# A change to a kernel

A Trainium2 kernel in raw Bass. Each change is traced through the code before it is run; then its result is given, and at the end why.

## The inputs

From the reference program:

~~~python
kernel_name = 'mk_conv_seq_d1_conv_nchw256_r4_8e952e'
~~~

The reference program's inputs, by name, type and shape:

~~~text
x: float32 [32, 64, 16, 16]
L0_conv_dw0_w: float32 [64, 1, 3, 3]
L0_conv_dw0_s: float32 [64]
L0_conv_dw0_b: float32 [64]
L0_conv_f0_w1: float32 [128, 64, 1, 1]
L0_conv_f0_s1: float32 [128]
L0_conv_f0_b1: float32 [128]
L0_conv_f0_w2: float32 [64, 128, 1, 1]
L0_conv_f0_s2: float32 [64]
L0_conv_f0_b2: float32 [64]
L0_conv_wq: float32 [64, 64]
L0_conv_wkv: float32 [128, 64]
L0_conv_pos: float32 [1, 49, 64]
L0_conv_scale_p: float32 [1, 1, 64]
L0_conv_dwc_w: float32 [16, 1, 5, 5]
L0_conv_dwc_b: float32 [16]
L0_conv_proj_w: float32 [64, 64]
L0_conv_proj_b: float32 [64]
L0_conv_dw1_w: float32 [64, 1, 3, 3]
L0_conv_dw1_s: float32 [64]
L0_conv_dw1_b: float32 [64]
L0_conv_f1_w1: float32 [128, 64, 1, 1]
L0_conv_f1_s1: float32 [128]
L0_conv_f1_b1: float32 [128]
L0_conv_f1_w2: float32 [64, 128, 1, 1]
L0_conv_f1_s2: float32 [64]
L0_conv_f1_b2: float32 [64]
~~~

## The kernel

This version passes the check below. Parts that the changes do not touch are left out, as marked.

~~~python
from contextlib import ExitStack
import numpy as np
# ... lines 3 to 9 stand in the diff
B, C, HW, HID = 32, 64, 16, 128
NH, HD, WR = 4, 16, 7
PX = HW * HW
NG = 8
GP = 2
GC = GP * PX
TOK = WR * HW
NT = 5
NS = 2 * NT
TC = 2 * C
GAP = PX + HW
RING = 3
# ... lines 22 to 31 stand in the diff
    for name, n in table:
        out[name] = (at, at + n)
        at += n
    return out, at
CCOL, CTOT = columns(CONSTS)
FCOL, FTOT = columns(FIRST)
WCOL, WTOT = columns(WEIGHTS)
def shape_constants():
    c = np.zeros((128, CTOT), np.float32)
    def put(name):
        a, b = CCOL[name]
        return c[:, a:b]
    put("ident")[:] = np.eye(128)
    tok = np.arange(128)
    band_ok = tok < TOK
    wx = np.minimum(tok % HW // WR, 2)
    n_band = tok // HW * WR + tok % HW - WR * wx
    pair, low = tok // 64, tok % 64
    bot_ok = low >= 32
    n_bot = (low // HW - 2) * WR + tok % HW - WR * wx
    same = wx[:, None] == wx[None]
    put("mask_band")[:] = same & band_ok[:, None] & band_ok[None]
    put("mask_bot")[:] = same & bot_ok[:, None] & bot_ok[None] & (pair[:, None] == pair[None])
    put("head_mask")[:] = (tok[:, None] % C // HD) == np.arange(NH)[None]
    put("win_band")[:] = (wx[:, None] == np.arange(3)[None]) & band_ok[:, None]
    for j in range(2):
# ... lines 58 to 69 stand in the diff
    for y_out in range(WR):
        for x_out in range(HW):
            for dy in range(5):
# ... lines 73 to 77 left out
class Count:
    def __init__(self, sem):
        self.sem, self.n = sem, 0
    def mark(self, ins):
        ins.then_inc(self.sem, 1)
        self.n += 1
        return self.n
def window_block_kernel(nc, x, first, weights, consts, matrix, x3_out, out):
    x_v = x.rearrange("(g i) (e c) h w -> g c (i e) (h w)", i=2 * GP, e=2)
    out_v = out.rearrange("(g j a) c h w -> g (a c) j (h w)", j=GP, a=2)
    with ExitStack() as ctx:
        def sb(name, *shape, dt=F32):
            return ctx.enter_context(nc.sbuf_tensor(name, list(shape), dt))
        def sem(name):
            return ctx.enter_context(nc.semaphore(name))
        ps = ctx.enter_context(nc.psum_tensor("ps", [128, 8 * 512], F32))
        def bank(k, n=1):
            return ps[:, 512 * k:512 * (k + n)]
        P_DW, P_H, P_QK, P_V = 0, 1, 3, 6
        cst = sb("cst", 128, CTOT)
        wts = sb("wts", 128, WTOT)
        fst = sb("fst", 128, FTOT)
        def cc(name, p=128):
            a, b = CCOL[name]
            return cst[0:p, a:b]
        def ww(name, p=128):
            a, b = WCOL[name]
            return wts[0:p, a:b]
        def ff(name, p=128):
            a, b = FCOL[name]
            return fst[0:p, a:b]
# ... lines 109 to 118 left out
        wqk = sb("wqk_bd", 128, 4, C)
        projc = sb("projc", 128, 1)
        sp = sb("sp", 128, 8, C)
        inv = sb("inv", 128, C)
        etile = sb("etile", 128, C)
# ... lines 124 to 132 stand in the diff
        t3 = sb("t3", 128, 2, NS, TC)
        s6 = sb("s6", 128, NS, TC)
        half2 = sb("half2", 128, 2 * NS, C // 2)
        nrm = sb("nrm", 128, 4, 20)
        foc = sb("foc", 128, 2, 20)
        kf = sb("kf", 128, NS, C)
# ... lines 139 to 145 left out
        qt = sb("qt", 128, GP, PX)
        y = sb("y", 128, NG, GC)
        tband = sb("tband", TOK, HD, TOK)
# ... lines 149 to 155 stand in the diff
        h_ps, h_ready, f_ps, res_ready = sem("h_ps"), sem("h_ready"), sem("f_ps"), sem("res_ready")
        qk_ps, v_ps, tq_ready, kraw_ready, tk_ready = sem("qk_ps"), sem("v_ps"), sem("tq_ready"), sem("kraw_ready"), sem("tk_ready")
        half2_ready, half6_ready = sem("half2_ready"), sem("half6_ready")
        sq_ready, t3_ready, s6_ready = sem("sq_ready"), sem("t3_ready"), sem("s6_ready")
        ratio_ready, foc_ready, kf_ready = sem("ratio_ready"), sem("foc_ready"), sem("kf_ready")
        v_ready, vm_ready = sem("v_ready"), sem("vm_ready")
        kv_ps, kv_ready, ks_ps, prod_ready, q2_ready = sem("kv_ps"), sem("kv_ready"), sem("ks_ps"), sem("prod_ready"), sem("q2_ready")
        qt_ps, qt_ready, y_ps, y_ready = sem("qt_ps"), sem("qt_ready"), sem("y_ps"), sem("y_ready")
# ... lines 164 to 194 stand in the diff
        def taps_of(m, tile, dx):
            v = xr[:, m % RING, :, 0:PX]
            v = v.rearrange("p (j t) n -> p t j n", j=GP) if m < NG else v.rearrange("p (t j) n -> p t j n", j=GP)
            v = v[:, tile].rearrange("p j (h w) -> p j h w", w=HW)
            return v[:, :, :, max(dx, 0):HW + min(dx, 0)]
        @block.sync
# ... lines 201 to 210 stand in the diff
                eng.dma_start(at[64:96, :, 0:PX - HW], x_v[m][:, :, HW:PX]).then_inc(xr_in[m % RING], 16)
            def spread(m):
                g = m - NG
                eng.wait_ge(x3_ready, g + 1)
                eng.wait_ge(dw_ps, m - RING + 1)
                eng.dma_start(x3_out[g], x3[:, g % 2, :, :].rearrange("p j n -> p (j n)")).then_inc(x3_stored, 16)
                eng.wait_ge(x3_stored, 16 * (g + 1))
                at = xr[:, m % RING, :, :].rearrange("p (t j) n -> p t (j n)", j=GP)
                n = GP * GAP
                src = x3_out[g].rearrange("(t c) n -> c t n", c=32)
                eng.dma_start(at[32:64], src).then_inc(xr_in[m % RING], 16)
                eng.dma_start(at[0:32, :, HW:n], src[:, :, 0:n - HW]).then_inc(xr_in[m % RING], 16)
                eng.dma_start(at[64:96, :, 0:n - HW], src[:, :, HW:n]).then_inc(xr_in[m % RING], 16)
# ... lines 224 to 238 stand in the diff
        def _(eng):
            eng.memset(x3[:, :, :, PX:GAP], 0.0).then_inc(zeroed, 1)
            eng.memset(wqk[:, :, :], 0.0).then_inc(zeroed, 1)
            eng.wait_ge(c_in, 16)
            def cubes(g):
# ... lines 244 to 247 left out
                eng.tensor_tensor(t3[:, g % 2, :, :], sq[:, :, :], tqk[:, g % 2, :, :], ALU.mult).then_inc(t3_ready, 1)
            def halves2(g):
# ... lines 250 to 253 left out
                eng.tensor_tensor(half2[:, :, :], halves[:, :, 0:C // 2], halves[:, :, C // 2:C], ALU.add).then_inc(half2_ready, 1)
# ... lines 255 to 258 left out
            def mask_band(g):
# ... lines 260 to 262 left out
                for w in range(3):
                    last = eng.tensor_scalar(vmb[:, w, :, :], vband[:, g, :, :], cc("win_band")[:, w:w + 1], 0.0,
                                             ALU.mult, ALU.add)
                last.then_inc(vm_ready, 1)
            def mask_bot(g):
                eng.wait_ge(v_ready, 2 * (g + 1))
                if g >= 1:
                    eng.wait_ge(kv_ps, g)
                for w in range(6):
                    last = eng.tensor_scalar(vmt[:, w, :, :], vbot[:, g, :, :], cc("win_bot")[:, w:w + 1], 0.0,
                                             ALU.mult, ALU.add)
                last.then_inc(vm_ready, 1)
            for g in range(NG):
                cubes(g)
                halves2(g)
                halves6(g)
                mask_bot(g)
# ... lines 280 to 286 stand in the diff
                if m >= 2:
                    eng.wait_ge(res_ready, m - 1)
                eng.activation(x1[:, m % 2, :], dw_bank(m), ACT.Identity, bias=ff(f"dw{s}b")).then_inc(x1_ready, 1)
            def hidden(m):
                s = m // NG
                for a in range(2):
                    eng.wait_ge(h_ps, 2 * m + a + 1)
                    if m >= 2 and a == 0:
                        eng.wait_ge(f_ps, m - 1)
                    eng.activation(hid[:, m % 2, a, :], bank(P_H + a), ACT.Relu,
                                   bias=ff(f"f{s}b1")).then_inc(h_ready, 1)
            def take_v(g):
                eng.wait_ge(v_ps, g + 1)
                src = ps[:, 512 * P_V:512 * P_V + 1024].rearrange("p (a n) -> p a n", a=2)
                eng.activation(vband[:, g, :, :].rearrange("p (t a) c -> p a t c", a=2),
                               src[:, :, 0:4 * C].rearrange("p a (t c) -> p a t c", c=C), ACT.Copy).then_inc(v_ready, 1)
                eng.activation(vbot[:, g, :, :], src[:, :, 4 * C:5 * C], ACT.Copy).then_inc(v_ready, 1)
            def squares(g):
                eng.wait_ge(tq_ready, g + 1)
                eng.wait_ge(tk_ready, g + 1)
                if g >= 1:
                    eng.wait_ge(ratio_ready, g)
                eng.activation(sq[:, :, :], tqk[:, g % 2, :, :], ACT.Square).then_inc(sq_ready, 1)
            def sixth(g):
                eng.wait_ge(t3_ready, g + 1)
                if g >= 1:
                    eng.wait_ge(ratio_ready, g)
                eng.activation(s6[:, :, :], t3[:, g % 2, :, :], ACT.Square).then_inc(s6_ready, 1)
            def ratio(g):
                eng.wait_ge(ratio_ready, g + 1)
                eng.activation(foc[:, g % 2, :], nrm[:, 3, :], ACT.Sqrt).then_inc(foc_ready, 1)
            def take_qt(g):
                eng.wait_ge(qt_ps, g + 1)
                eng.activation(qt[:, :, :], bank(P_V).rearrange("p (j n) -> p j n", j=GP), ACT.Copy).then_inc(qt_ready, 1)
            def take_kv(g):
                eng.wait_ge(kv_ps, g + 1)
                if g >= 1:
                    eng.wait_ge(y_ps, g)
                src = ps[:, 512 * P_QK:512 * P_QK + 1536].rearrange("p (k n) -> p k n", k=3)[:, :, 0:384]
                for h in range(NH):
                    last = eng.activation(kv[:, :, :].rearrange("p (k s) c -> p k (s c)", k=3)[:, :, h:384:NH],
                                          src[:, :, h:384:NH], ACT.Copy, scale=cc("head_mask")[:, h:h + 1])
                last.then_inc(kv_ready, 1)
            def take_y(g):
                eng.wait_ge(y_ps, g + 1)
                eng.activation(y[:, g, :], bank(P_V + 1), ACT.Copy).then_inc(y_ready, 1)
            def take_fm(c):
                eng.wait_ge(fm_ps, c + 1)
                half, part = chunk(c)
                if part < 4:
                    src = bank(FM_BANK[c])[0:TOK].rearrange("p (d s h) -> p s d h", d=4, h=NH)
                    dst = fmband[:, 32 * half:32 * half + 32, 16 * part:16 * part + 16]
                else:
# ... lines 340 to 392 stand in the diff
                        last = eng.matmul(dst[:, :, max(-dx, 0):HW - max(dx, 0)], dwst[:, s, tile % 2, dx + 1, :],
                                          taps_of(m, tile, dx), start=(dx == 0), stop=(dx == 1))
                last.then_inc(dw_ps, 1)
            def ffn1(m):
                s = m // NG
# ... lines 398 to 409 stand in the diff
            def ffn2(m):
                s = m // NG
                for a in range(2):
                    eng.wait_ge(h_ready, 2 * m + a + 1)
                    last = eng.matmul(dw_bank(m)[64 * a:64 * a + 64], w2t[:, s, :], hid[:, m % 2, a, :], start=True, stop=True)
                last.then_inc(f_ps, 1)
# ... lines 416 to 422 stand in the diff
                for t in range(4):
                    at = PX * (t % 2) + TOK * (t // 2)
                    for a in range(2):
                        p = slice(64 * a, 64 * a + 64)
                        o = 512 * (P_QK + a) + TC * t
                        eng.matmul(ps[:, o:o + TC], x2[p, g, at:at + 128], wqk[p, 2 * a:2 * a + 2, :],
                                   start=True, stop=True)
                for j in range(GP):
                    at, o = PX * j + PX - 64, 512 * (P_QK + 2)
                    last = eng.matmul(ps[64 * j:64 * j + 64, o:o + 2 * TC], x2[:, g, at:at + 64],
# ... lines 433 to 442 stand in the diff
                    at = PX * (t % 2) + TOK * (t // 2)
                    for a in range(2):
                        p = slice(64 * a, 64 * a + 64)
                        o = 512 * (P_V + a) + C * t
                        eng.matmul(ps[:, o:o + C], x2[p, g, at:at + 128], ww("wv")[p], start=True, stop=True)
                for j in range(GP):
                    at = PX * j + PX - 64
                    for a in range(2):
                        p = slice(64 * a, 64 * a + 64)
                        o = 512 * (P_V + a) + 4 * C
                        last = eng.matmul(ps[64 * j:64 * j + 64, o:o + C], x2[p, g, at:at + 64], ww("wv")[p],
                                          start=True, stop=True)
                last.then_inc(v_ps, 1)
            def key_value(g):
                eng.wait_ge(kf_ready, g + 1)
                eng.wait_ge(vm_ready, 2 * (g + 1))
                if g + 1 < NG:
                    eng.wait_ge(kraw_ready, g + 2)
                    eng.wait_ge(tq_ready, g + 2)
                for t in range(4):
                    b, j = divmod(t, 2)
# ... lines 464 to 467 left out
                for a in range(2):
                    o = 512 * (P_QK + 2)
                    last = eng.matmul(ps[64 * a:64 * a + 64, o:o + 384], kf[:, 8 + a, :],
                                      vmt[:, :, a, :], start=True, stop=True)
# ... lines 472 to 490 stand in the diff
                v = bank(P_V).rearrange("p (j n) -> p j n", j=GP)
                eng.transpose(v[:, :, PX - 64:PX], q2[:, 8:10, :].rearrange("p s c -> p (s c)"), ident)
                for t in range(4):
                    b, j = divmod(t, 2)
                    last = eng.transpose(v[:, j, TOK * b:TOK * b + TOK], q2[0:TOK, 2 * t:2 * t + 2, :].rearrange("p s c -> p (s c)"), cc("ident", TOK)[:, 0:TOK])
                last.then_inc(qt_ps, 1)
            def attend(g):
                eng.wait_ge(kv_ready, g + 1)
                eng.wait_ge(qt_ready, g + 1)
                for j in range(GP):
                    for wy in range(3):
                        for wx in range(3):
                            slot = (6 * j + 3 * wy + wx if wy < 2 else 12 + 3 * j + wx)
                            ry, rx = slice(WR * wy, min(WR * wy + WR, HW)), slice(WR * wx, min(WR * wx + WR, HW))
                            for a in range(2):
# ... lines 506 to 509 left out
                                last = eng.matmul(dst, kv[p, slot, :], src, start=True, stop=True)
                last.then_inc(y_ps, 1)
            def window_conv(c):
# ... lines 513 to 516 left out
                if same:
                    eng.wait_ge(fm_ready, same[-1] + 1)
                eng.wait_ge(v_ready, 8 * (half + 1))
                gs = slice(4 * half, 4 * half + 4)
                out_ps = bank(FM_BANK[c])
                if part < 4:
                    for d in range(4):
                        dc = 4 * part + d
                        last = eng.matmul(out_ps[0:TOK, 128 * d:128 * d + 128], tband[:, dc, :],
                                          vband[0:TOK, gs, :, NH * dc:NH * dc + NH].rearrange("p g s h -> p (g s) h"),
                                          start=True, stop=True)
                else:
                    for dc in range(HD):
                        for p in (slice(32, 64), slice(96, 128)):
                            last = eng.matmul(out_ps[p, 32 * dc:32 * dc + 32], tbot[p, dc, :],
                                              vbot[p, gs, :, NH * dc:NH * dc + NH].rearrange("p g s h -> p (g s) h"),
# ... lines 533 to 540 stand in the diff
                eng.transpose(v[:, :, PX - 64:PX], fmbot[:, 2 * g:2 * g + 2, :].rearrange("p s c -> p (s c)"), ident)
                for t in range(4):
                    b, j = divmod(t, 2)
                    s = 8 * g + 2 * t
                    last = eng.transpose(v[:, j, TOK * b:TOK * b + TOK],
                                         fmband[:, s:s + 2, :].rearrange("p s c -> p (s c)"), cc("ident", TOK)[:, 0:TOK])
                last.then_inc(tp_ps, 1)
            def project(g):
                eng.wait_ge(ysum_ready, g + 1)
                if g >= 1:
# ... lines 551 to 599 stand in the diff
            def link(ins):
                eng.wait_ge(dve_step, step.mark(ins))
            def spread_taps(s):
                link(eng.tensor_tensor(dwr[:, s, :, :], ff(f"dw{s}w", 96).rearrange("p (e x) -> p e x", e=2),
# ... lines 604 to 609 left out
            def residual(m):
                s, g = divmod(m, NG)
                eng.wait_ge(f_ps, m + 1)
                eng.wait_ge(x1_ready, m + 1)
                dst = x2[:, g, :] if s == 0 else y[:, g, :]
                eng.scalar_tensor_tensor(dst, dw_bank(m), ff(f"f{s}b2"), x1[:, m % 2, :], ALU.add, ALU.add)\
                   .then_inc(res_ready, 1)
            def qk_src():
                return ps[:, 512 * P_QK:512 * P_QK + NS * TC].rearrange("p (s n) -> p s n", s=NS)
            def q_t(g):
                eng.wait_ge(qk_ps, g + 1)
                if g >= 2:
                    eng.wait_ge(t3_ready, g - 1)
                eng.scalar_tensor_tensor(tqk[:, g % 2, :, 0:C], qk_src()[:, :, 0:C], 0.0,
                                         etile[:, :].unsqueeze(1).broadcast_to([128, NS, C]), ALU.max, ALU.add)\
                   .then_inc(tq_ready, 1)
            def k_raw(g):
                eng.wait_ge(qk_ps, g + 1)
                if g >= 1:
                    eng.wait_ge(tk_ready, g)
                eng.tensor_tensor(kraw[:, :, :], qk_src()[:, :, C:TC], pose[:, :, :], ALU.add).then_inc(kraw_ready, 1)
            def k_t(g):
                eng.wait_ge(kraw_ready, g + 1)
                if g >= 2:
                    eng.wait_ge(t3_ready, g - 1)
                    eng.wait_ge(sq_ready, g - 1)
                eng.scalar_tensor_tensor(tqk[:, g % 2, :, C:TC], kraw[:, :, :], 0.0,
                                         etile[:, :].unsqueeze(1).broadcast_to([128, NS, C]), ALU.max, ALU.add)\
                   .then_inc(tk_ready, 1)
            def norm2(g):
                eng.wait_ge(half2_ready, g + 1)
                step.mark(eng.tensor_reduce(nrm[:, 0, :], half2[:, :, :], AX_X, ALU.add))
            def norm6(g):
                eng.wait_ge(half6_ready, g + 1)
                link(eng.tensor_reduce(nrm[:, 1, :], s6[:, :, :].rearrange("p s (k c) -> p (s k) c", c=C)[:, :, 0:C // 2], AX_X, ALU.add))
                link(eng.reciprocal(nrm[:, 2, :], nrm[:, 1, :]))
                eng.tensor_tensor(nrm[:, 3, :], nrm[:, 0, :], nrm[:, 2, :], ALU.mult).then_inc(ratio_ready, 1)
            def ratio_of(g, qk, n):
                f = foc[:, g % 2, :].rearrange("p (s k) -> p s k", k=2)[:, :, qk]
                return f.unsqueeze(2).broadcast_to([128, NS, n])
            def k_focus(g):
# ... lines 651 to 657 stand in the diff
                eng.tensor_tensor(q2[:, :, :], ps[:, o:o + NS * C].rearrange("p (s c) -> p s c", s=NS),
                                  t3[:, g % 2, :, 0:C], ALU.mult).then_inc(prod_ready, 1)
            def q_scale(g):
# ... lines 661 to 670 left out
            def q_final(g):
# ... lines 672 to 679 left out
                eng.tensor_tensor(q2[:, 8:10, :].rearrange("p s (h c) -> p s h c", c=HD),
                                  t3[:, g % 2, 8:10, 0:C].rearrange("p s (h c) -> p s h c", c=HD),
                                  r[:, 32:40, :].rearrange("p (s h) c -> p s h c", h=NH), ALU.mult).then_inc(q2_ready, 1)
            def add_fm(g):
                eng.wait_ge(tp_ps, g + 1)
                eng.wait_ge(y_ready, g + 1)
                eng.tensor_tensor(y[:, g, :], y[:, g, :], turn_bank(g), ALU.add).then_inc(ysum_ready, 1)
            def attended(g):
                m = NG + g
# ... lines 689 to 696 stand in the diff
            eng.memset(xr[0:32, :, :, 0:HW], 0.0).then_inc(xr_zero, 1)
            eng.memset(xr[64:96, :, :, PX - HW:PX], 0.0).then_inc(xr_zero, 1)
            def scale_ffn(s):
                eng.tensor_tensor(w1t[:, s, :], ww(f"w1_{s}"), ww(f"f{s}s1"), ALU.mult)
# ... lines 701 to 710 stand in the diff
            link(eng.tensor_scalar(sp[:, 5, :], sp[:, 2, :], 1.0, None, ALU.subtract))
            link(eng.tensor_scalar(sp[:, 6, :], sp[:, 5, :], 0.0, None, ALU.is_equal))
# ... lines 713 to 735 stand in the diff
            link(eng.tensor_tensor(kpad[:, 3, :], kpad[:, 2, :], kpad[:, 2, :], ALU.mult))
            link(eng.tensor_reduce(kpn[:, 0:1], kpad[:, 3, :], AX_X, ALU.add))
            link(eng.tensor_tensor(kpad[:, 4, :], kpad[:, 2, :], kpad[:, 3, :], ALU.mult))
            link(eng.tensor_tensor(kpad[:, 3, :], kpad[:, 4, :], kpad[:, 4, :], ALU.mult))
# ... lines 740 to 792 stand in the diff
    f = {k.replace("L0_conv_", ""): np.ascontiguousarray(v) for k, v in inputs.items()}
    dt = f["x"].dtype
    consts, tokens = shape_constants()
    order = np.arange(C).reshape(NH, HD).T.ravel()
    w, first = np.zeros((128, WTOT), dt), np.zeros((128, FTOT), dt)
    def put(name, value, times=1):
        a, b = WCOL[name] if name in WCOL else FCOL[name]
        value = value.reshape(value.shape[0], -1)
        for k in range(times):
            n = value.shape[0]
            (w if name in WCOL else first)[n * k:n * k + n, a:a + value.shape[1]] = value
# ... lines 804 to 822 left out
    proj = np.zeros((2, C, 2, C), dt)
# ... lines 824 to 834 left out
~~~

## The check

Each version is built for the chip and then run in the instruction-level simulator with its race detector on. The run must end, and the outputs must be finite and agree with the reference within bounds. A version can fail by a data race, a semaphore race, a deadlock, NaN or inf, wrong values, a read of memory that it has not written, or a refusal by the build. The simulator fills memory that was never written with NaN and refuses most reads of bytes that still belong to an earlier tile.

## Change 1, to the kernel above

~~~diff
--- before.py
+++ after.py
@@ -3,7 +3,6 @@
 import concourse.bass as bass
 from concourse import mybir
 F32 = mybir.dt.float32
-BF16 = mybir.dt.bfloat16
 ALU = mybir.AluOpType
 ACT = mybir.ActivationFunctionType
 AX_X = mybir.AxisListType.X
@@ -22,10 +21,10 @@
 TILES = 4
 EPS = 1e-6
 CONSTS = [("ident", 128), ("mask_band", 128), ("mask_bot", 128), ("head_mask", NH),
-          ("win_band", 3), ("win_bot", 6), ("pad_sum", 96), ("pad_of", 256)]
+          ("win_band", 3), ("win_bot", 6), ("pad_sum", 128)]
 FIRST = [("eye3", 32), ("dw0w", 6), ("dw0s", 2), ("dw0b", 1), ("dw1w", 6), ("dw1s", 2), ("dw1b", 1),
-         ("f0b1", 1), ("f0b2", 1), ("f1b1", 1), ("f1b2", 1), ("dwcb", 1), ("projb", 1)]
-WEIGHTS = [("w1_0", 128), ("f0s1", 128), ("w2_0", C), ("f0s2", C), ("scale", C), ("wqk", 128), ("wv", C),
+         ("f0b1", 1), ("f0b2", 1), ("f1b1", 1), ("f1b2", 1), ("dwcb", 1), ("projb", 1), ("scale", C)]
+WEIGHTS = [("w1_0", 128), ("f0s1", 128), ("w2_0", C), ("f0s2", C), ("wqk", 128), ("wv", C),
            ("postok", 2 * C), ("pos", C), ("proj", 128), ("w1_1", 128), ("f1s1", 128), ("w2_1", C), ("f1s2", C)]
 def columns(table):
     at, out = 0, {}
@@ -58,12 +57,11 @@
         put("win_bot")[:, 3 * j:3 * j + 3] = (wx[:, None] == np.arange(3)[None]) & (bot_ok & (pair == j))[:, None]
     n = np.arange(WR * WR)
     right, below = n % WR >= 2, n // WR >= 2
-    for part in (0, 32, 64):
-        for kind, padding in enumerate([right, below, right | below]):
-            put("pad_sum")[0:WR * WR, part + kind] = padding
-        put("pad_of")[part, 0:128] = band_ok & (wx == 2)
-        put("pad_of")[part + 1, 128:256] = bot_ok & (wx < 2)
-        put("pad_of")[part + 2, 128:256] = bot_ok & (wx == 2)
+    for row, padding in ((TOK, right), (0, below), (1, right | below)):
+        put("pad_sum")[0:WR * WR, row] = padding
+    put("mask_band")[TOK] = band_ok & (wx == 2)
+    put("mask_bot")[0] = bot_ok & (wx < 2)
+    put("mask_bot")[1] = bot_ok & (wx == 2)
     return c, [np.where(ok, n_of, 0) for n_of, ok in ((n_band, band_ok), (n_bot, bot_ok))]
 def window_matrix(w):
     t = np.zeros((TOK, HD, TOK), w.dtype)
@@ -124,9 +122,6 @@
         pose = sb("pose", 128, NS, C)
         kpad = sb("kpad", 49, 6, C)
         kpn = sb("kpn", 49, 4)
-        padr = sb("padr", 96, C)
-        padrhs = sb("padrhs", 96, 8, C, dt=BF16)
-        pad_of = sb("pad_of", 96, 2, 128, dt=BF16)
         tqk = sb("tqk", 128, 2, NS, TC)
         kraw = sb("kraw", 128, NS, C)
         sq = sb("sq", 128, NS, TC)
@@ -149,7 +144,7 @@
         tbot = sb("tbot", 128, HD, 32)
         fmband = sb("fmband", TOK, NG * 8, C)
         fmbot = sb("fmbot", 128, NG * 2, C)
-        f_in, w_in, c_in, t_in = sem("f_in"), sem("w_in"), sem("c_in"), sem("t_in")
+        f_in, w1_in, w2_in, c_in, t_in = sem("f_in"), sem("w1_in"), sem("w2_in"), sem("c_in"), sem("t_in")
         xr_in = [sem(f"xr_in{k}") for k in range(RING)]
         zeroed, xr_zero = sem("zeroed"), sem("xr_zero")
         x3_ready, dw_ps, x1_ready = sem("x3_ready"), sem("dw_ps"), sem("x1_ready")
@@ -164,31 +159,29 @@
         fm_ps, fm_ready = sem("fm_ps"), sem("fm_ready")
         tp_ps, ysum_ready, pj_ps = sem("tp_ps"), sem("ysum_ready"), sem("pj_ps")
         stored = sem("stored")
-        exp_ready, ln_ready, pad_root = sem("exp_ready"), sem("ln_ready"), sem("pad_root")
-        projc_ps, pads_ps, projc_read = sem("projc_ps"), sem("pads_ps"), sem("projc_read")
+        exp_ready, ln_ready, pad_root, warmed = sem("exp_ready"), sem("ln_ready"), sem("pad_root"), sem("warmed")
+        pads_ps, projc_read = sem("pads_ps"), sem("projc_read")
         abs_ready, u_ready, taps_ready, ffn_ready = sem("abs_ready"), sem("u_ready"), sem("taps_ready"), sem("ffn_ready")
-        qk_ready, pad_ratio, pads_focused, set_up = sem("qk_ready"), sem("pad_ratio"), sem("pads_focused"), sem("set_up")
+        qk_ready, pad_ratio, pads_focused = sem("qk_ready"), sem("pad_ratio"), sem("pads_focused")
         x3_stored = sem("x3_stored")
         dve_step, pads_taken = sem("dve_step"), sem("pads_taken")
         FM_SLOTS = {4: [0, 1, 2, 3, 4], 8: [5, 6, 7, 8, 9]}
         FM_BANK = [1, 2, 1, 2, 1, 1, 2, 1, 2, 1]
         FM_PARTS = [2, 0, 1, 3, 4, 0, 2, 3, 1, 4]
-        SLOTS = 2 * NG
-        LATE = NG + 2
-        LEAD = 3
-        DW_BANK = [0] * LATE + [7, 0, 5, 6, 7, 0]
+        LAST = NG + 1
+        AHEAD = 2
+        FM_FIRST = 5
+        DW_BANK = [0, 7] + [0] * 10 + [5, 6, 7, 0]
         def chunk(c):
             return c // 5, FM_PARTS[c]
         def chunks_before(n):
             return sum(len(chunks) for slot, chunks in FM_SLOTS.items() if slot < n)
         def dw_bank(m):
             return bank(DW_BANK[m])
-        def bank_before(m):
-            return max((k for k in range(m) if DW_BANK[k] == DW_BANK[m]), default=-1)
         def turn_bank(g):
-            return bank(1 if g < 5 else 3)
+            return bank(1 if g < NG - 1 else 3)
         def project_bank(g):
-            return bank(2 if g < 5 else 4)
+            return bank(2 if g < NG - 1 else 4)
         def loads(m):
             return 48 * len(range(m % RING, m + 1, RING))
         block = ctx.enter_context(nc.Block())
@@ -201,10 +194,8 @@
         def _(eng):
             eng.dma_start(fst[:, :], first).then_inc(f_in, 16)
             def load(m):
-                if m == 0:
-                    eng.wait_ge(xr_zero, 2)
-                if m >= 1:
-                    eng.wait_ge(dw_ps, max(m - RING + 1, 1))
+                if m >= RING:
+                    eng.wait_ge(dw_ps, m - RING + 1)
                 at = xr[:, m % RING, :, :]
                 eng.dma_start(at[32:64, :, 0:PX], x_v[m]).then_inc(xr_in[m % RING], 16)
                 eng.dma_start(at[0:32, :, HW:PX], x_v[m][:, :, 0:PX - HW]).then_inc(xr_in[m % RING], 16)
@@ -224,15 +215,23 @@
             def store(g):
                 eng.wait_ge(res_ready, NG + g + 1)
                 eng.dma_start(out_v[g], y[:, g, :].rearrange("p (j n) -> p j n", j=GP)).then_inc(stored, 16)
+            half = WCOL["f0s2"][1]
             load(0)
-            eng.dma_start(wts[:, :], weights).then_inc(w_in, 16)
-            for m in range(1, NG):
+            eng.dma_start(wts[:, 0:half], weights[:, 0:half]).then_inc(w1_in, 16)
+            load(1)
+            eng.dma_start(wts[:, half:WTOT], weights[:, half:WTOT]).then_inc(w2_in, 16)
+            for m in range(2, NG):
                 load(m)
-            for g in range(NG):
+            spread(NG)
+            for g in range(1, 5):
                 spread(NG + g)
-                if g >= LEAD:
-                    store(g - LEAD)
-            for g in range(NG - LEAD, NG):
+                if g < 4:
+                    store(g - 1)
+            spread(NG + 5)
+            spread(NG + 6)
+            store(3)
+            spread(NG + 7)
+            for g in range(4, NG):
                 store(g)
             eng.wait_ge(stored, 16 * NG)
         @block.gpsimd
@@ -280,7 +279,6 @@
                 mask_band(g)
         @block.scalar
         def _(eng):
-            eng.dma_start(cst[:, :], consts).then_inc(c_in, 16)
             def widened(m):
                 s = m // NG
                 eng.wait_ge(dw_ps, m + 1)
@@ -340,53 +338,71 @@
                     src = bank(FM_BANK[c]).rearrange("p (d s h) -> p s d h", d=HD, h=NH)
                     dst = fmbot[:, 8 * half:8 * half + 8, :]
                 eng.activation(dst.rearrange("p s (d h) -> p s d h", h=NH), src, ACT.Copy).then_inc(fm_ready, 1)
-            eng.wait_ge(c_in, 16)
+            eng.wait_ge(f_in, 16)
             eng.wait_ge(abs_ready, 1)
             eng.activation(sp[:, 1, :], sp[:, 0, :], ACT.Exp, scale=-1.0).then_inc(exp_ready, 1)
             eng.wait_ge(u_ready, 1)
             eng.activation(sp[:, 3, :], sp[:, 2, :], ACT.Ln).then_inc(ln_ready, 1)
+            eng.wait_ge(w1_in, 16)
+            eng.dma_start(cst[:, :], consts).then_inc(c_in, 16)
             widened(0)
             hidden(0)
-            eng.wait_ge(dw_ps, 1)
+            widened(1)
+            hidden(1)
+            squares(0)
+            widened(2)
+            take_v(0)
+            hidden(2)
+            eng.wait_ge(pad_ratio, 1)
+            eng.activation(kpn[:, 2:3], kpn[:, 3:4], ACT.Sqrt).then_inc(pad_root, 1)
+            sixth(0)
+            widened(3)
+            hidden(3)
+            ratio(0)
             eng.dma_start(tband[:, :, :], matrix).then_inc(t_in, 16)
             eng.dma_start(tbot[32:64, :, :], matrix[0:32, :, 0:32]).then_inc(t_in, 16)
             eng.dma_start(tbot[96:128, :, :], matrix[0:32, :, 0:32]).then_inc(t_in, 16)
-            eng.wait_ge(pad_ratio, 1)
-            eng.activation(kpn[:, 2:3], kpn[:, 3:4], ACT.Sqrt).then_inc(pad_root, 1)
-            for n in range(1, LATE):
+            eng.wait_ge(c_in, 16)
+            for n in range(2, LAST):
                 g1, g2 = n - 1, n - 2
-                if g1 < NG:
-                    squares(g1)
-                widened(n)
-                if g1 < NG:
-                    take_v(g1)
-                if 0 <= g2:
-                    take_kv(g2)
-                hidden(n)
-                if 0 <= g2:
-                    take_qt(g2)
-                if g1 < NG:
-                    sixth(g1)
+                squares(g1)
+                widened(n + AHEAD)
+                take_v(g1)
+                take_kv(g2)
+                hidden(n + AHEAD)
+                take_qt(g2)
+                sixth(g1)
                 for k in FM_SLOTS.get(n, []):
                     take_fm(k)
-                if g1 < NG:
-                    ratio(g1)
-                if 0 <= g2:
-                    take_y(g2)
-            widened(LATE)
-            for n in range(LATE, SLOTS):
-                if n + 1 < SLOTS:
-                    widened(n + 1)
-                hidden(n)
+                ratio(g1)
+                take_y(g2)
+            widened(LAST + AHEAD)
+            take_kv(NG - 1)
+            take_qt(NG - 1)
+            hidden(LAST + AHEAD)
+            take_y(NG - 1)
+            for m in range(LAST + AHEAD + 1, 2 * NG):
+                widened(m)
+                hidden(m)
         @block.tensor
         def _(eng):
             def conv(m):
                 s = m // NG
                 eng.wait_ge(xr_in[m % RING], loads(m))
-                if DW_BANK[m] == 7 and bank_before(m) < 0:
+                if m == 0:
+                    eng.wait_ge(xr_zero, 2)
+                elif m == 2:
+                    eng.wait_ge(res_ready, 1)
+                elif 2 < m < 12:
+                    eng.wait_ge(res_ready, m)
+                elif m == 12:
+                    eng.wait_ge(kv_ready, NG)
+                elif m == 13:
+                    eng.wait_ge(qt_ready, NG)
+                elif m == 14:
                     eng.wait_ge(y_ready, NG)
-                elif bank_before(m) >= 0:
-                    eng.wait_ge(res_ready, bank_before(m) + 1)
+                elif m == 15:
+                    eng.wait_ge(res_ready, 12)
                 for dx in (0, -1, 1):
                     for tile in range(TILES):
                         dst = dw_bank(m)[32 * tile:32 * tile + 32].rearrange("p (r w) -> p r w", w=HW)
@@ -398,12 +414,15 @@
                 eng.wait_ge(x1_ready, m + 1)
                 if m >= 1:
                     eng.wait_ge(h_ready, 2 * m)
-                if m == 2:
-                    eng.wait_ge(pads_taken, 1)
-                if m > min(FM_SLOTS):
-                    eng.wait_ge(fm_ready, chunks_before(m))
-                if 0 <= m + LEAD - NG < 5:
-                    eng.wait_ge(x3_ready, m + LEAD - NG + 1)
+                n = m - AHEAD
+                if n > min(FM_SLOTS):
+                    eng.wait_ge(fm_ready, chunks_before(n))
+                if FM_FIRST <= n < LAST:
+                    eng.wait_ge(x3_ready, n - FM_FIRST + 1)
+                elif n == LAST:
+                    eng.wait_ge(x3_ready, 6)
+                elif n == LAST + 1:
+                    eng.wait_ge(x3_ready, 7)
                 for a in range(2):
                     p = slice(64 * a, 64 * a + 64)
                     eng.matmul(bank(P_H + a), w1t[p, s, :], x1[p, m % 2, :], start=True, stop=True).then_inc(h_ps, 1)
@@ -416,7 +435,6 @@
             def project_qk(g):
                 if g == 0:
                     eng.wait_ge(qk_ready, 1)
-                    eng.wait_ge(projc_read, 1)
                 eng.wait_ge(res_ready, g + 1)
                 if g >= 2:
                     eng.wait_ge(kv_ready, g - 1)
@@ -433,10 +451,14 @@
                                       wqk[:, :, :].rearrange("p s c -> p (s c)"), start=True, stop=True)
                 last.then_inc(qk_ps, 1)
             def pad_sums():
+                eng.wait_ge(c_in, 16)
+                eng.wait_ge(v_ready, 2)
                 eng.wait_ge(pads_focused, 1)
-                eng.wait_ge(h_ready, 4)
-                eng.matmul(bank(P_H)[0:96, 0:64], cc("pad_sum", 49), kpad[:, 5, :], start=True, stop=True).then_inc(pads_ps, 1)
+                eng.matmul(bank(7)[:, 447:448], ww("proj"), ff("dwcb"), start=True, stop=True)
+                eng.matmul(bank(7)[:, 448:512], cc("pad_sum", 49), kpad[:, 5, :], start=True, stop=True).then_inc(pads_ps, 1)
             def project_v(g):
+                if g == 0:
+                    eng.wait_ge(res_ready, 2)
                 if g >= 1:
                     eng.wait_ge(prod_ready, g)
                 for t in range(4):
@@ -472,19 +494,17 @@
                 last.then_inc(kv_ps, 1)
             def key_sum(g):
                 eng.wait_ge(kf_ready, g + 1)
+                eng.wait_ge(v_ready, 2 * (g + 1))
                 if g == 0:
-                    eng.wait_ge(set_up, 1)
-                eng.wait_ge(v_ready, 2 * (g + 1))
+                    eng.wait_ge(projc_read, 1)
+                    eng.wait_ge(pads_taken, 1)
                 if g >= 1:
                     eng.wait_ge(qt_ready, g)
                     eng.wait_ge(y_ready, g)
                 o = 512 * P_V
-                eng.matmul(ps[:, o:o + 512], cc("mask_band"), kf[:, 0:8, :].rearrange("p s c -> p (s c)"), start=True, stop=False)
-                eng.matmul(ps[:, o:o + 512], pad_of[:, 0, :], padrhs[:, :, :].rearrange("p s c -> p (s c)"),
-                           start=False, stop=True)
-                eng.matmul(ps[:, o + 512:o + 640], cc("mask_bot"), kf[:, 8:10, :].rearrange("p s c -> p (s c)"), start=True, stop=False)
-                eng.matmul(ps[:, o + 512:o + 640], pad_of[:, 1, :],
-                           padrhs[:, 0:2, :].rearrange("p s c -> p (s c)"), start=False, stop=True).then_inc(ks_ps, 1)
+                eng.matmul(ps[:, o:o + 512], cc("mask_band"), kf[:, 0:8, :].rearrange("p s c -> p (s c)"), start=True, stop=True)
+                eng.matmul(ps[:, o + 512:o + 640], cc("mask_bot"), kf[:, 8:10, :].rearrange("p s c -> p (s c)"),
+                           start=True, stop=True).then_inc(ks_ps, 1)
             def turn_q(g):
                 eng.wait_ge(q2_ready, g + 1)
                 eng.wait_ge(v_ready, 2 * min(g + 2, NG))
@@ -533,8 +553,14 @@
                                               start=True, stop=True)
                 last.then_inc(fm_ps, 1)
             def turn_fm(g):
-                eng.wait_ge(fm_ready, chunks_before(g + NG - LEAD))
-                eng.wait_ge(h_ready, 2 * (g + NG - LEAD))
+                if g < 4:
+                    eng.wait_ge(fm_ready, chunks_before(g + FM_FIRST))
+                    eng.wait_ge(h_ready, 2 * (g + FM_FIRST + AHEAD))
+                elif g == NG - 1:
+                    eng.wait_ge(kv_ready, NG)
+                else:
+                    eng.wait_ge(fm_ready, 10)
+                    eng.wait_ge(h_ready, 24 if g == 6 else 22)
                 if g >= 1:
                     eng.wait_ge(ysum_ready, g)
                 v = turn_bank(g).rearrange("p (j n) -> p j n", j=GP)
@@ -551,49 +577,70 @@
                     eng.wait_ge(x3_ready, g)
                 eng.matmul(project_bank(g), ww("proj"), y[:, g, :],
                            start=True, stop=True).then_inc(pj_ps, 1)
+            eng.wait_ge(zeroed, 2)
+            zeros = wqk[:, :, :].rearrange("p s c -> p (s c)")
+            for k in range(7):
+                last = eng.matmul(bank(P_H + 1)[:, 0:256], zeros[:, 0:128], zeros, start=True, stop=True)
+            last.then_inc(warmed, 1)
             eng.wait_ge(taps_ready, 1)
             conv(0)
             eng.wait_ge(ffn_ready, 1)
             ffn1(0)
-            eng.matmul(bank(3)[:, 0:1], ww("proj"), ff("dwcb"), start=True, stop=True).then_inc(projc_ps, 1)
+            conv(1)
             ffn2(0)
-            eng.wait_ge(c_in, 16)
-            for n in range(1, LATE):
-                g1, g2, c = n - 1, n - 2, n + LEAD - NG
-                if g1 < NG:
+            ffn1(1)
+            eng.wait_ge(w2_in, 16)
+            project_qk(0)
+            ffn2(1)
+            conv(2)
+            ffn1(2)
+            project_v(0)
+            ffn2(2)
+            pad_sums()
+            project_qk(1)
+            conv(3)
+            ffn1(3)
+            ffn2(3)
+            for n in range(2, LAST):
+                g1, g2, c = n - 1, n - 2, n - FM_FIRST
+                if n > 2:
                     project_qk(g1)
                 if 0 <= c:
                     turn_fm(c)
-                if 0 <= g2:
-                    key_sum(g2)
-                conv(n)
-                if g1 < NG:
-                    project_v(g1)
+                key_sum(g2)
+                conv(n + AHEAD)
+                project_v(g1)
                 if 0 <= c:
                     project(c)
-                if 0 <= g2:
-                    key_value(g2)
-                ffn1(n)
-                if 0 <= g2:
-                    turn_q(g2)
-                ffn2(n)
-                if n == 1:
-                    pad_sums()
+                key_value(g2)
+                ffn1(n + AHEAD)
+                turn_q(g2)
+                ffn2(n + AHEAD)
                 for k in FM_SLOTS.get(n, []):
                     window_conv(k)
-                if 0 <= g2:
-                    attend(g2)
-            conv(LATE)
-            for n in range(LATE, SLOTS):
-                c = n + LEAD - NG
-                if c < NG:
-                    turn_fm(c)
-                if n + 1 < SLOTS:
-                    conv(n + 1)
-                ffn1(n)
-                if c < NG:
-                    project(c)
-                ffn2(n)
+                attend(g2)
+            turn_fm(4)
+            key_sum(7)
+            project(4)
+            turn_fm(5)
+            conv(11)
+            project(5)
+            key_value(7)
+            turn_q(7)
+            ffn1(11)
+            attend(7)
+            ffn2(11)
+            turn_fm(6)
+            conv(12)
+            project(6)
+            turn_fm(7)
+            ffn1(12)
+            project(7)
+            for m in range(12, 2 * NG - 1):
+                conv(m + 1)
+                ffn2(m)
+                ffn1(m + 1)
+            ffn2(2 * NG - 1)
         @block.vector
         def _(eng):
             step = Count(dve_step)
@@ -651,7 +698,10 @@
                 eng.wait_ge(foc_ready, g + 1)
                 if g >= 1:
                     eng.wait_ge(kv_ps, g)
-                eng.tensor_tensor(kf[:, :, :], t3[:, g % 2, :, C:TC], ratio_of(g, 1, C), ALU.mult).then_inc(kf_ready, 1)
+                f = ratio_of(g, 1, C)
+                for p, slots in ((slice(0, TOK), slice(0, 8)), (slice(32, 64), slice(8, 10)), (slice(64, 128), slice(8, 10))):
+                    last = eng.tensor_tensor(kf[p, slots, :], t3[p, g % 2, slots, C:TC], f[p, slots], ALU.mult)
+                last.then_inc(kf_ready, 1)
             def q_dot(g):
                 eng.wait_ge(ks_ps, g + 1)
                 o = 512 * P_V
@@ -689,8 +739,8 @@
                 eng.wait_ge(pj_ps, g + 1)
                 if g == 0:
                     eng.wait_ge(zeroed, 1)
-                else:
-                    eng.wait_ge(xr_in[(m - 2) % RING], loads(m - 2))
+                elif g >= 2:
+                    eng.wait_ge(x3_stored, 16 * (g - 1))
                 eng.scalar_tensor_tensor(x3[:, g % 2, :, 0:PX], project_bank(g).rearrange("p (j n) -> p j n", j=GP),
                                          projc[:, 0:1], x2[:, g, :].rearrange("p (j n) -> p j n", j=GP),
                                          ALU.add, ALU.add).then_inc(x3_ready, 1)
@@ -701,10 +751,8 @@
                 eng.tensor_tensor(w2t[:, s, :], ww(f"w2_{s}"), ww(f"f{s}s2"), ALU.mult).then_inc(ffn_ready, 1)
             eng.wait_ge(f_in, 16)
             spread_taps(0).then_inc(taps_ready, 1)
-            eng.wait_ge(w_in, 16)
-            link(eng.tensor_scalar(sp[:, 4, :], ww("scale"), -1.0, None, ALU.mult))
-            eng.tensor_tensor(sp[:, 0, :], ww("scale"), sp[:, 4, :], ALU.max).then_inc(abs_ready, 1)
-            scale_ffn(0)
+            link(eng.tensor_scalar(sp[:, 4, :], ff("scale"), -1.0, None, ALU.mult))
+            eng.tensor_tensor(sp[:, 0, :], ff("scale"), sp[:, 4, :], ALU.max).then_inc(abs_ready, 1)
             eng.wait_ge(exp_ready, 1)
             eng.tensor_scalar(sp[:, 2, :], sp[:, 1, :], 1.0, None, ALU.add).then_inc(u_ready, 1)
             eng.wait_ge(u_ready, 1)
@@ -713,23 +761,30 @@
             link(eng.tensor_tensor(sp[:, 5, :], sp[:, 5, :], sp[:, 6, :], ALU.add))
             link(eng.reciprocal(sp[:, 5, :], sp[:, 5, :]))
             link(eng.tensor_tensor(sp[:, 5, :], sp[:, 5, :], sp[:, 1, :], ALU.mult))
+            eng.wait_ge(w1_in, 16)
+            scale_ffn(0)
             eng.wait_ge(ln_ready, 1)
             link(eng.tensor_tensor(sp[:, 6, :], sp[:, 3, :], sp[:, 6, :], ALU.add))
             link(eng.tensor_tensor(sp[:, 6, :], sp[:, 6, :], sp[:, 5, :], ALU.mult))
-            link(eng.scalar_tensor_tensor(sp[:, 7, :], ww("scale"), 0.0, sp[:, 6, :], ALU.max, ALU.add))
+            link(eng.scalar_tensor_tensor(sp[:, 7, :], ff("scale"), 0.0, sp[:, 6, :], ALU.max, ALU.add))
             link(eng.reciprocal(inv[:, :], sp[:, 7, :]))
-            eng.wait_ge(zeroed, 2)
+            link(eng.tensor_scalar(etile[:, :], inv[:, :], EPS, None, ALU.mult))
+            eng.wait_ge(warmed, 1)
+            eng.wait_ge(w2_in, 16)
             for a in range(2):
                 p = slice(64 * a, 64 * a + 64)
                 last = eng.tensor_tensor(wqk[p, 2 * a:2 * a + 2, :], ww("wqk")[p].rearrange("p (s c) -> p s c", s=2),
                                          inv[p].unsqueeze(1).broadcast_to([64, 2, C]), ALU.mult)
             last.then_inc(qk_ready, 1)
+            residual(0)
             for kind, slots in ((0, slice(0, 8)), (1, slice(8, 10))):
                 n = slots.stop - slots.start
-                eng.tensor_tensor(pose[:, slots, :], ww("postok")[:, C * kind:C * kind + C].unsqueeze(1).broadcast_to([128, n, C]),
-                                  inv[:, :].unsqueeze(1).broadcast_to([128, n, C]), ALU.mult)
-            link(eng.tensor_scalar(etile[:, :], inv[:, :], EPS, None, ALU.mult))
-            residual(0)
+                link(eng.tensor_tensor(pose[:, slots, :], ww("postok")[:, C * kind:C * kind + C].unsqueeze(1).broadcast_to([128, n, C]),
+                                       inv[:, :].unsqueeze(1).broadcast_to([128, n, C]), ALU.mult))
+            k_raw(0)
+            q_t(0)
+            k_t(0)
+            residual(1)
             link(eng.tensor_tensor(kpad[:, 0, :], ww("pos", 49), inv[0:49, :], ALU.mult))
             link(eng.tensor_scalar(kpad[:, 1, :], ww("pos", 49), 0.0, EPS, ALU.max, ALU.add))
             link(eng.tensor_tensor(kpad[:, 2, :], kpad[:, 1, :], inv[0:49, :], ALU.mult))
@@ -740,53 +795,55 @@
             link(eng.tensor_reduce(kpn[:, 1:2], kpad[:, 3, :], AX_X, ALU.add))
             link(eng.reciprocal(kpn[:, 1:2], kpn[:, 1:2]))
             eng.tensor_tensor(kpn[:, 3:4], kpn[:, 0:1], kpn[:, 1:2], ALU.mult).then_inc(pad_ratio, 1)
-            eng.wait_ge(projc_ps, 1)
-            eng.tensor_tensor(projc[:, :], bank(3)[:, 0:1], ff("projb"), ALU.add).then_inc(projc_read, 1)
-            def take_pad_sums():
-                eng.wait_ge(pads_ps, 1)
-                eng.tensor_copy(padr[:, :], bank(P_H)[0:96, 0:64]).then_inc(pads_taken, 1)
-                eng.wait_ge(pads_taken, 1)
-            def pads():
-                eng.wait_ge(c_in, 16)
-                eng.tensor_copy(pad_of[:, :, :], cc("pad_of", 96).rearrange("p (k n) -> p k n", k=2))
-                link(eng.tensor_copy(padrhs[:, 0, :], padr[:, :]))
-                for rest in ((32, 64), (64,)):
-                    for at in rest:
-                        p = slice(at, at + 32)
-                        link(eng.tensor_tensor(padr[p, :], padr[p, :], padrhs[p, 0, :], ALU.subtract))
-                        link(eng.tensor_copy(padrhs[p, 0, :], padr[p, :]))
-                for s in range(1, 8):
-                    last = eng.tensor_copy(padrhs[:, s, :], padrhs[:, 0, :])
-                last.then_inc(set_up, 1)
-            for n in range(1, SLOTS):
-                g1, g2, c = n - 1, n - 2, n + LEAD - NG
-                if g1 < NG:
+            residual(2)
+            eng.wait_ge(pad_root, 1)
+            eng.tensor_scalar(kpad[:, 5, :], kpad[:, 4, :], kpn[:, 2:3], None, ALU.mult).then_inc(pads_focused, 1)
+            k_raw(1)
+            q_t(1)
+            k_t(1)
+            norm2(0)
+            eng.wait_ge(pads_ps, 1)
+            eng.tensor_tensor(projc[:, :], bank(7)[:, 447:448], ff("projb"), ALU.add).then_inc(projc_read, 1)
+            eng.tensor_copy(kf[96:128, 0:8, :], bank(7)[96:128, 448:512].unsqueeze(1).broadcast_to([32, 8, C]))
+            eng.tensor_copy(kf[0:32, 8:10, :], bank(7)[0:32, 448:512].unsqueeze(1).broadcast_to([32, 2, C])).then_inc(pads_taken, 1)
+            residual(3)
+            norm6(0)
+            eng.wait_ge(pads_taken, 1)
+            k_focus(0)
+            for n in range(2, LAST):
+                g1, g2, c = n - 1, n - 2, n - FM_FIRST
+                if n > 2:
                     k_raw(g1)
                     q_t(g1)
                     k_t(g1)
-                if 0 <= c < NG:
+                if 0 <= c:
                     add_fm(c)
-                if n == 1:
-                    eng.wait_ge(pad_root, 1)
-                    eng.tensor_scalar(kpad[:, 5, :], kpad[:, 4, :], kpn[:, 2:3], None, ALU.mult).then_inc(pads_focused, 1)
-                if n == 2:
-                    take_pad_sums()
-                    pads()
                 if n == 3:
                     spread_taps(1).then_inc(taps_ready, 1)
                     scale_ffn(1)
-                if 0 <= g2 < NG:
-                    q_dot(g2)
-                    q_scale(g2)
-                    q_final(g2)
-                if 0 <= c < NG:
+                q_dot(g2)
+                q_scale(g2)
+                q_final(g2)
+                if 0 <= c:
                     attended(c)
-                if g1 < NG:
-                    norm2(g1)
-                residual(n)
-                if g1 < NG:
-                    norm6(g1)
-                    k_focus(g1)
+                norm2(g1)
+                residual(n + AHEAD)
+                norm6(g1)
+                k_focus(g1)
+            add_fm(4)
+            q_dot(7)
+            q_scale(7)
+            q_final(7)
+            attended(4)
+            add_fm(5)
+            attended(5)
+            residual(11)
+            add_fm(6)
+            attended(6)
+            add_fm(7)
+            attended(7)
+            for m in range(12, 2 * NG):
+                residual(m)
 def kernel(**inputs):
     import concourse.bacc as bacc
     from concourse.bass_utils import run_bass_kernel_spmd
~~~

### Trace

1. The diff by hunk.
- BF16 goes. `pad_of` goes, `pad_sum` widens to 128, and `scale` moves to FIRST.
- Pad rows enter `mask_band[112]`, `mask_bot[0]` and `mask_bot[1]`. Tiles `padr`, `padrhs`, `pad_of` go.
- `w_in` splits into `w1_in`/`w2_in`; `warmed` is added; `set_up` and `projc_ps` go.
- DW_BANK becomes m0:0, m1:7, m2-11:0, 12:5, 13:6, 14:7, 15:0. `turn_bank`/`project_bank` are 1/2 for g<7, else 3/4.
- Sync: loads lose `xr_zero`, weights load in two parts, stores are reordered. Scalar: the `cst` load is later, and widened/hidden run two ahead.
- Tensor: new waits in conv, ffn1, project_v, turn_fm, key_sum and pad_sums, a warm-up, a new order. Vector: kf in three pieces, pads copied into kf, `x3_stored` guards x3, a new order.

2. Does the pad arithmetic hold? `pad_sum` sends "right" to output partition 112, "below" to 0, both to 1. The copies fill `kf[96:128, 0:8]` and `kf[0:32, 8:10]`. k_focus then writes 0:112 of slots 0:8, and 32:64 and 64:128 of slots 8:10. Row 112 and rows 0, 1 survive; rows 113-127 and 2-31 hold zeros. `mask_band[112]` adds to wx==2, `mask_bot[0]` to wx<2 and `mask_bot[1]` to wx==2, the same split as the old `pad_of`. Every kf byte is written.

3. Do pad rows leak into key_value? For the bottom, `vmt` is v times `win_bot`, zero on rows 0-31, so they add 0. For the band, `win_band` is zero on row 112. The band matmul lines are left out, but either row range gives the same sum.

4. Start partitions 0, 32, 64, 96 with lengths 112 or 32, 32, 64, 32 are quadrant-aligned. Pad matmul: lhsT [49,128], moving [49,64], output 128 rows. The two `start=True` groups share bank 7; by the Trainium skill's PSUM page the flag clears bits, not data, and neither group accumulates later.

5. Bank 7 early. conv(1) and ffn2(1) write it, residual(1) reads it, project_v(0) waits `res_ready` 2. take_v(0) reads it, pad_sums waits `v_ready` 2. The vector copies wait `pads_ps`, key_sum(0) waits `projc_read` and `pads_taken`. No overlap remains.

6. Does project_qk(1) overwrite banks 3-5 before k_raw(0) and q_t(0) read them? It waits only `res_ready` 2. The vector order is residual(0), k_raw(0), q_t(0), k_t(0), residual(1), and the VectorE queue is strict FIFO, so residual(1)'s mark follows both reads. project_qk(2) waits `kv_ready` 1, behind key_value(0)'s `kraw_ready` 2 and `tq_ready` 2.

7. Bank 0: conv(2) waits `res_ready` 1, conv(3) waits 3, conv(11) waits 11, conv(15) waits 12. conv(12) in bank 5 waits `kv_ready` 8; conv(13) in bank 6 `qt_ready` 8; conv(14) in bank 7 `y_ready` 8. Each names the last reader.

8. Banks 1, 2. ffn1(m) waits `h_ready` 2m. At n=4, window_conv follows ffn2(6), which waited `h_ready` 14, so the unprinted window_conv lines are not needed for that order. turn_fm(0) waits fm 5 and `h_ready` 14. ffn1(7) waits `fm_ready` 5 and `x3_ready` 1; ffn1(10) waits `x3_ready` 4. turn_fm(4) waits fm 10 and `h_ready` 22. ffn1(11) waits x3 6, turn_fm(6) `h_ready` 24, ffn1(12) x3 7. turn_fm(7) in bank 3 waits `kv_ready` 8, covering project(7) in bank 4 too.

9. Can loads without `xr_zero` collide with the memsets? DMAs write `[0:32, HW:PX]` and `[64:96, 0:PX-HW]`; memsets write `[0:32, 0:HW]` and `[64:96, PX-HW:PX]`. They are disjoint, and conv(0) waits `xr_zero` 2 before any read. Later spreads lie behind `dw_ps`. load(3) waits `dw_ps` 1, so slot semaphores never count two loads at once.

10. x3: attended(g>=2) waits `x3_stored` 16(g-1), which is the DMA of g-2 landed. spread fills xr from `x3_out`, not x3, so x3 is free then.

11. Late constants. scale_ffn(0) uses columns up to 128+128+64+64=384, exactly `half`, after `w1_in`. wqk, pos, proj and wv follow `w2_in` on vector and tensor. `ff("scale")` follows `f_in`; `put` chooses FCOL when the name is not in WCOL. Scalar's `head_mask` follows its `c_in` wait, tensor's ident follows pad_sums' `c_in`, gpsimd waits itself.

12. Warm-up: gpsimd zeroes wqk, tensor waits `zeroed` 2, and the vector write of wqk waits `warmed` 1. Bank 2 is rewritten later by ffn1(0) on the same engine. `pose`, `etile`, `inv` are linked before k_raw(0)/q_t(0). The kf pad copy is followed by a wait on `pads_taken` before k_focus(0).

13. Does the prologue hang? qk_ready, ffn2(0), residual(0), project_qk(0), k_raw(0), ffn2(1), residual(1), project_v(0), take_v(0), hidden(2), ffn2(2), residual(2). Scalar's sqrt needs `pad_ratio`, marked before residual(2). pads_focused follows pad_root, then pad_sums, project_qk(1), conv(3), widened(3), ffn2(3), residual(3). sixth(0) needs gpsimd's cubes(0), needing `c_in` and squares(0), both earlier. ratio(0) follows hidden(3); norm6(0) follows residual(3). It advances.

14. Middle trip n=6: attended(0) ran at n=5, so spread(8) can finish (`dw_ps` 6) before conv(8). conv(8)'s second-stage taps were made at vector n=3, ahead of residual(7), whose `res_ready` 8 conv(8) awaits. store(0) needs residual(8) at n=6, before spread(10), which conv(10) needs at n=8.

15. Tail. conv(11) needs spread(11), behind store(1) and residual(9). project(5) needs add_fm(5), behind q_final(7) and attended(4), whose inputs key_sum(7) and project(4) are issued before. ffn1(11) needs attended(5). attend(7) needs take_kv(7) and take_qt(7), both ahead of hidden(11). conv(12) needs spread(12), behind store(2) and residual(10). store(3) needs residual(11), and spread(15) needs `dw_ps` 13 and `x3_ready` 8. attended(7) needs 96 on `x3_stored`, reached by spread(13). No cycle appears.

16. x1 and hid: widened(m) waits `res_ready` m-1 and hidden(m) waits `f_ps` m-1, which match depth two. y[g] is rewritten by residual(8+g) after attended(g) waited `pj_ps`.

17. Weighed: no printed line gives a fault. The riskiest access is the reuse of bank 7 and of kf rows for the pads, closed by `pads_taken` and `projc_read` in key_sum(0), and by the kf pieces that avoid row 112 and rows 0-31. What remains is the unprinted waits, whose producers keep their relative order. The forecast is a pass.

Verdict before the run: it passes the check (chance of passing: 85 in 100).

### Result

The version passed the check. It also gave the right result on a Trainium2 chip.

## Why change 1 passed

A near version failed with a data race:

~~~text
PsumBankConflict: PSUM bank conflict (core 0): DVE READ(ps) and the earlier PE WRITE(ps) both use PSUM bank 5, partitions 0-31, and nothing orders them: the earlier instruction is PE instruction #48 and engine DVE is only synchronized with PE instructions through #47.
Prior Instruction I-728 :  PE Matmult out=[dt.float32@ps_set+3007:[[4096, 128], [1, 1]]] in=[dt.float32@fst_set+54:[[120, 128], [1, 1]], dt.float32@wts_set+768:[[1280, 128], [1, 128]]] start_tensor_calc=True stop_tensor_calc=True tile_size=(128, 128) tile_position=(0, 0)  update:S[projc_ps]++1
[cut]
~~~

From that version to this one (the hunks that bear on the fault; 2 others are left out):

~~~diff
--- before.py
+++ after.py
@@ -453,6 +453,8 @@
             def pad_sums():
                 eng.wait_ge(c_in, 16)
+                eng.wait_ge(v_ready, 2)
                 eng.wait_ge(pads_focused, 1)
-                eng.matmul(bank(5)[:, 448:512], cc("pad_sum", 49), kpad[:, 5, :], start=True, stop=True).then_inc(pads_ps, 1)
+                eng.matmul(bank(7)[:, 447:448], ww("proj"), ff("dwcb"), start=True, stop=True)
+                eng.matmul(bank(7)[:, 448:512], cc("pad_sum", 49), kpad[:, 5, :], start=True, stop=True).then_inc(pads_ps, 1)
             def project_v(g):
                 if g == 0:
@@ -496,4 +496,7 @@
                 eng.wait_ge(kf_ready, g + 1)
                 eng.wait_ge(v_ready, 2 * (g + 1))
+                if g == 0:
+                    eng.wait_ge(projc_read, 1)
+                    eng.wait_ge(pads_taken, 1)
                 if g >= 1:
                     eng.wait_ge(qt_ready, g)
@@ -589,5 +592,4 @@
             eng.wait_ge(w2_in, 16)
             project_qk(0)
-            eng.matmul(bank(5)[:, 447:448], ww("proj"), ff("dwcb"), start=True, stop=True).then_inc(projc_ps, 1)
             ffn2(1)
             conv(2)
@@ -800,10 +802,9 @@
             q_t(1)
             k_t(1)
-            eng.wait_ge(projc_ps, 1)
-            eng.tensor_tensor(projc[:, :], bank(5)[:, 447:448], ff("projb"), ALU.add).then_inc(projc_read, 1)
             norm2(0)
             eng.wait_ge(pads_ps, 1)
-            eng.tensor_copy(kf[96:128, 0:8, :], bank(5)[96:128, 448:512].unsqueeze(1).broadcast_to([32, 8, C]))
-            eng.tensor_copy(kf[0:32, 8:10, :], bank(5)[0:32, 448:512].unsqueeze(1).broadcast_to([32, 2, C])).then_inc(pads_taken, 1)
+            eng.tensor_tensor(projc[:, :], bank(7)[:, 447:448], ff("projb"), ALU.add).then_inc(projc_read, 1)
+            eng.tensor_copy(kf[96:128, 0:8, :], bank(7)[96:128, 448:512].unsqueeze(1).broadcast_to([32, 8, C]))
+            eng.tensor_copy(kf[0:32, 8:10, :], bank(7)[0:32, 448:512].unsqueeze(1).broadcast_to([32, 2, C])).then_inc(pads_taken, 1)
             residual(3)
             norm6(0)
~~~

The riskiest place is the small `projc` matmul. The near version wrote `bank(5)[:, 447:448]` right after `project_qk(0)`. The message's `ps_set+3007` is 5·512+447, and its update names `projc_ps`. `qk_src()` covers banks 3 to 5, and `k_raw(0)` and `q_t(0)` wait only `qk_ps` 1. That covers PE through #47, likely the last projection matmul, but not #48. The reader is likely `k_raw(0)`, since the message names only a DVE read. The columns are disjoint, yet the Trainium skill's PSUM page puts the hazard per bank × 32-partition quadrant, and the message applies it to partitions 0-31.

Here both small matmuls sit in `pad_sums`, in bank 7. `eng.wait_ge(v_ready, 2)` places them after ScalarE's `take_v(0)` reads. VectorE reads them after `pads_ps` 1, which is on the second matmul, and matmuls complete in program order. The next bank 7 writer, `key_sum(0)`, waits `projc_read` and `pads_taken`.

In the kernel before change 1 the matmul used `bank(3)[:, 0:1]`, and `project_qk(0)` waited `projc_read`. That kept it ahead of any projection.

The trace in hindsight. The forecast was right. Step 5 decided it: it orders bank 7 from `project_v(0)` through `take_v(0)` and `pads_ps` to `key_sum(0)`. Step 6 adds the bank 3 to 5 reads against `project_qk(1)`. The recount gives `half` 384, `h_ready` 14 for `turn_fm(0)`, and 96 on `x3_stored` for `attended(7)`. Step 3 rests partly on left-out `key_value` lines, and step 13 on left-out `cubes` lines; the pass settles both in the simulator, and the separate chip run gave the right result. The trace did not look at why the `projc` matmul left the projection banks, which the near version shows to be the sharp point.

To carry over. When a small matmul is tucked into spare columns of a PSUM bank, check that every other engine's access to that bank and quadrant is ordered with that very matmul, since a reader's wait on the matmul just before it does not cover it.
